# A change to a kernel

A Trainium2 kernel in raw Bass. Each change is traced through the code before it is run; then its result is given, and at the end why.

## The inputs

From the reference program:

~~~python
kernel_name = 'mk_macaron_d1_jaxref_r4_02c34a'
~~~

The reference program's inputs, by name, type and shape:

~~~text
L0_attn_x: float32 [8, 512, 256]
L0_attn_Wq: float32 [256, 256]
L0_attn_Wk: float32 [256, 256]
L0_attn_Wv: float32 [256, 256]
L0_attn_Wb: float32 [256, 4]
L0_attn_qc_w: float32 [256, 4]
L0_attn_kc_w: float32 [256, 4]
L0_attn_vc_w: float32 [256, 4]
L0_attn_fir_s: float32 [4, 64, 3]
L0_attn_fir_l: float32 [4, 64, 31]
L0_attn_gW1: float32 [1280, 128]
L0_attn_gb1: float32 [128]
L0_attn_gW2: float32 [128, 4]
L0_attn_gb2: float32 [4]
L0_attn_temp: float32 [4]
L0_attn_eps_floor: float32 [4, 4]
L0_attn_onorm_w: float32 [64]
L0_attn_Wo: float32 [256, 256]
L0_ffn_w1: float32 [256, 1024]
L0_ffn_b1: float32 [1024]
L0_ffn_w2: float32 [1024, 256]
L0_ffn_b2: float32 [256]
~~~

## The kernel

This version passes the check below. Parts that the changes do not touch are left out, as marked.

~~~python
from contextlib import ExitStack
import concourse.bass as bass
from concourse import mybir
F32 = mybir.dt.float32
F32R = mybir.dt.float32r
ALU = mybir.AluOpType
ACT = mybir.ActivationFunctionType
AX = mybir.AxisListType
SEQS, T, C = 8, 512, 256
P = 128
TILES = T // P
HALVES = C // P
HEADS, D = 4, 64
HID = 1024
KT = HID // P
CHUNK = 32
CPT = P // CHUNK
UNITS = TILES * HEADS
BR = 4
CONV = 4
GROUPS = C // 32
LONG, SHORT = 31, 3
TAPG = 8
# ... lines 24 to 26 left out
def macaron_kernel(nc, x, Wq, Wk, Wv, Wb, qc_w, kc_w, vc_w, fir_s, fir_l, gW1, gb1, gW2, gb2,
                   temp, eps_floor, onorm_w, Wo, w1, b1, w2, b2, out):
    ctx = ExitStack()
    with ctx:
        def sb(name, shape, dt=F32):
            return ctx.enter_context(nc.sbuf_tensor(name, shape, dt))
        def sem(name):
            return ctx.enter_context(nc.semaphore(name))
# ... lines 35 to 38 left out
        ident = sb("ident", [P, P])
# ... lines 40 to 49 left out
        wb_pad = sb("wb_pad", [P, HALVES, 32])
        conv_col = sb("conv_col", [P, 3, HALVES, CONV])
# ... lines 52 to 54 left out
        kq_sel = sb("kq_sel", [P, HALVES, 32])
        gb1_col = sb("gb1_col", [P, 1])
        w2g_pad = sb("w2g_pad", [P, 2, 32])
        temp_col, tinv_col, gb2_col, gbt_col = (sb(n, [P, 1]) for n in ("temp_col", "tinv_col", "gb2_col", "gbt_col"))
# ... lines 59 to 73 left out
        sq = arena[:, 5, :].rearrange("p (n t) -> p n t", n=2)
# ... lines 75 to 78 left out
        x_in = sb("x_in", [P, TILES, C])
# ... lines 80 to 86 left out
        h_f = sb("h_f", [P, 2, T])
        h_hi, h_lo = sb("h_hi", [P, RING, T], F32R), sb("h_lo", [P, RING, T], F32R)
        conv_acc = sb("conv_acc", [P, 2, T])
        qk_fm = sb("qk_fm", [P, HALVES, 2, T])
        v_fm = sb("v_fm", [P, HALVES, T])[:, :, :]
# ... lines 92 to 99 left out
        f_fm = sb("f_fm", [P, HEADS, T])
        rows_fm = sb("rows_fm", [96, T])
        rows_tok = sb("rows_tok", [P, 3, UNITS])
        nrm, inv = sb("nrm", [P, 2, UNITS]), sb("inv", [P, 2, UNITS])
        c1, c2n = sb("c1", [P, UNITS]), sb("c2n", [P, UNITS])
# ... lines 105 to 110 left out
        du = sb("du", [P, 2, HALVES, D])
        ms_tok, mx_tok = sb("ms_tok", [P, UNITS + HEADS, BR]), sb("mx_tok", [P, UNITS + HEADS, BR])
# ... lines 113 to 119 stand in the diff
        lmax, lsum, linv = (sb(n, [P, UNITS]) for n in ("lmax", "lsum", "linv"))
        mix_w = sb("mix_w", [P, UNITS, BR])
# ... lines 122 to 137 left out
        STATE = 7
        MERGE = [("y1", (5, 6)), ("x12", (0, 1)), ("t21", (7,)), ("y2", (5, 6)), ("xab", (0, 1))]
        RECUR = [("rec", (5, 6)), ("o", (0, 1) * TILES), ("state", (STATE,))]
# ... lines 141 to 164 stand in the diff
                self.i = None if mode == "head" else i
                self.j = 0 if mode == "head" else None if mode == "tail" else i + 1
                self.front, self.back = mode != "tail", mode != "head"
# ... lines 168 to 185 left out
        def claim(pe, at, what, k=0):
            b, uses, _ = content(at, what, k)
            pe.wait_ge(emptied[b], uses)
            return BANKS[b], filled[b]
        def where(at, what, k=0):
            b, _, _ = content(at, what, k)
            return BANKS[b], filled[b]
        def arrive(eng, at, what, k=0):
            b, _, fills = content(at, what, k)
            eng.wait_ge(filled[b], fills)
            return BANKS[b], emptied[b]
        def copied(eng, at, what, k=0):
            b, uses, _ = content(at, what, k)
            eng.wait_ge(emptied[b], uses + 1)
# ... lines 200 to 204 left out
        x_loaded = sem("x_loaded")
# ... lines 206 to 219 left out
        tap_made = sem("tap_made")
        conv_made = sem("conv_made")
        silu_made = sem("silu_made")
        v_stored = sem("v_stored")
        v_shifted = sem("v_shifted")
# ... lines 225 to 230 stand in the diff
        inverted = sem("inverted")
        t_stored, t_loaded = sem("t_stored"), sem("t_loaded")
# ... lines 233 to 239 left out
        s_made = sem("s_made")
        dl_made = sem("dl_made")
# ... lines 242 to 252 stand in the diff
        mix_squared = sem("mix_squared")
        onrm_made = sem("onrm_made")
        oroot_made = sem("oroot_made")
        norm_made = sem("norm_made")
        passed = sem("passed")
# ... lines 258 to 264 stand in the diff
        x_v = x.rearrange("b (t p) c -> b p t c", p=P)
        out_v = out.rearrange("b (t p) c -> b p t c", p=P)
# ... lines 267 to 274 left out
        def _(sp):
            sp.sem_inc(y_stored, 1)
            loads = 0
            def load(dst, src, **kw):
                nonlocal loads
                loads += 1
                sp.dma_start(dst, src, **kw).then_inc(c_loaded, 16)
            def load_x(n):
                src = x_v[n:n + 1] if isinstance(n, int) else x_v[bass.ds(n, 1)]
                sp.dma_start(x_in[:, :, :], src.rearrange("a p t c -> (a p) t c")).then_inc(x_loaded, 16)
# ... lines 285 to 325 left out
            sp.wait_ge(const_made, CONST_MADE)
            def one_pass(at):
                if at.front:
                    j = at.j
# ... lines 330 to 336 stand in the diff
                        sp.dma_start(v_shift[32 * s:32 * s + 32, :, PAD + s:PAD + T],
                                     v_dram.rearrange("h (g c) t -> c (h g) t", c=32)[:, :, 0:T - s]).then_inc(v_shifted, 16)
                    sp.wait_ge(l_made, j + 1)
                    sp.dma_start(l_dram.rearrange("c i u j -> (c i) u j"), l_tok[:, :, :]).then_inc(l_stored, 16)
                    sp.wait_ge(l_stored, 16 * j + 16)
# ... lines 342 to 344 left out
                    sp.wait_ge(inverted, INV_STEPS * j + INV_STEPS)
                    sp.dma_start(tt_dram.rearrange("c u j i -> (c u) j i"), l_turned[:, :, :]).then_inc(t_stored, 16)
                    sp.dma_start(t_dram.rearrange("c u i j -> (c u) i j"), l_inv[:, :, :]).then_inc(t_stored, 16)
                    sp.wait_ge(t_stored, 32 * j + 32)
# ... lines 349 to 351 left out
                    sp.wait_ge(fir_done, j + 1)
# ... lines 353 to 357 left out
                if at.back:
                    i = at.i
                    sp.wait_ge(y_made, 2 * i + 2)
                    dst = out_v[i:i + 1] if isinstance(i, int) else out_v[bass.ds(i, 1)]
# ... lines 362 to 457 left out
        def _(act):
            act.wait_ge(ffn_loaded, 4 * 16)
            def root(n, seq):
                act.wait_ge(var_made[n], seq + 1)
                act.activation(std[n], std[n], ACT.Sqrt).then_inc(std_made[n], 1)
            def high(at, n, seq, what):
                for h in range(HALVES):
                    bank, _ = arrive(act, at, what, h)
                    act.activation(xt_hi[:, h, :], bank, ACT.Copy).then_inc(xhi_made[n], 1)
            def gelu(at, f, seq, m):
                bank, read = arrive(act, at, ("upa", "upc")[f], m)
                if m >= 2:
                    act.wait_ge(h_split[f], KT * seq + m - 1)
                act.activation(h_f[:, m % 2, :], bank, ACT.Gelu, bias=b1_col[:, m:m + 1]).then_inc(read, 1)
            def out_of(at, what, k, dst, func=ACT.Copy, src=None, **kw):
                bank, read = arrive(act, at, what, k)
                act.activation(dst, bank if src is None else src(bank), func, **kw).then_inc(read, 1)
            def stat_square(at, n):
# ... lines 476 to 480 left out
                src = (dv_tok if n % 2 else f_tok)[:, us, :, :].rearrange("p u s d -> p (u s d)")
                act.activation(sq[:, n % 2, :], src, ACT.Square).then_inc(stat_squared, 1)
# ... lines 483 to 496 stand in the diff
                        gelu(at, 0, j, m)
                def du_copy(t):
                    act.wait_ge(du_ready, TILES * i + t + 1)
                    act.activation(du[:, :, :, :], psum[:, 5:7, 0:HALVES * D].rearrange("p a (h d) -> p a h d", h=HALVES),
                                   ACT.Copy).then_inc(du_made, 1)
                def s_copy(t):
                    act.wait_ge(s_ready, (TILES - 1) * i + t + 1)
                    act.activation(s_sb[:, :, :], BANKS[STATE][:, 0:HALVES * D].rearrange("p (h d) -> p h d", h=HALVES),
                                   ACT.Copy).then_inc(s_made, 1)
                def pairs(bank):
                    return bank.rearrange("p (u j) -> p u j", j=CHUNK)
                if at.back:
# ... lines 509 to 513 left out
                    out_of(at, "t21", 0, t_low[32:64, :, :, 0:CHUNK],
                           src=lambda b: b[32:64, :].rearrange("p (g u j) -> p g u j", g=2, j=CHUNK))
# ... lines 516 to 552 left out
                if at.front:
                    high(at, 1, j, "ln2")
# ... lines 555 to 592 stand in the diff
                    for h in range(2):
                        out_of(at, "fir", h, f_fm[:, h, :])
# ... lines 595 to 618 stand in the diff
                if at.next:
                    high(at, 0, j + 1, "next")
                if at.mode == "head":
# ... lines 622 to 628 left out
        def _(pe):
            pe.wait_ge(const_made, IDENT_MADE)
            def gate_sums(at):
                pe.wait_ge(const_made, CONST_MADE)
                pe.wait_ge(c_loaded, C_LOADED * 16)
                bank, full = claim(pe, at, "sums", 0)
# ... lines 635 to 638 left out
                last.then_inc(full, 1)
                bank, full = claim(pe, at, "sums", 1)
# ... lines 641 to 646 left out
            def turn(at, what, k, src):
                bank, full = claim(pe, at, what, k)
                for n in range(4):
                    last = pe.transpose(bank[:, P * n:P * n + P], src(n), ident[:, :])
                last.then_inc(full, 1)
# ... lines 652 to 655 left out
            def to_tok(at, what, src):
                for t in range(2):
                    turn(at, what, t, lambda n: src(n % 2)[:, P * (2 * t + n // 2):P * (2 * t + n // 2) + P])
# ... lines 659 to 662 left out
            def ffn_step(at, f, seq, n):
                kind, m, k = STEPS[n]
                up, outs = ("upa", "outa") if f == 0 else ("upc", "outc")
                if kind == "up":
                    bank, full = claim(pe, at, up, m) if k == 0 else where(at, up, m)
                    if m == 0 and k == 0 and f == 0:
                        pe.wait_ge(next_ready, seq + 1)
                    elif m == 0 and k == 0:
                        copied(pe, at, "ln3", 0)
                        copied(pe, at, "ln3", 1)
                    cols = slice(P * m, P * m + P)
                    last = product3(pe, bank, w1_hi[:, k, cols], w1_lo[:, k, cols], xt_hi[:, k, :], xt_lo[:, k, :],
                                    k == 0, k == HALVES - 1)
                    if k == HALVES - 1:
                        last.then_inc(full, 1)
                else:
                    if k == 0:
                        pe.wait_ge(h_split[f], KT * seq + m + 1)
                    bank, full = claim(pe, at, outs, k) if m == 0 else where(at, outs, k)
                    for t in (2 * k, 2 * k + 1):
                        last = product3(pe, bank[:, C * (t % 2):C * (t % 2) + C], h_hi[:, m % RING, P * t:P * t + P],
                                        h_lo[:, m % RING, P * t:P * t + P], w2_hi[:, m, :], w2_lo[:, m, :],
                                        m == 0 and t % 2 == 0, m == KT - 1, skip_group_check=True)
                    if m == KT - 1:
                        last.then_inc(full, 1)
                    elif k == 1:
                        last.then_inc(h_used[f], 1)
# ... lines 690 to 792 left out
            def projection(at, what, m, which):
                bank, full = claim(pe, at, what, m)
                cols = slice(P * m, P * m + P)
                for k in range(HALVES):
                    last = product3(pe, bank, wqkv_hi[:, which, k, cols], wqkv_lo[:, which, k, cols], xt_hi[:, k, :],
                                    xt_lo[:, k, :], k == 0, k == HALVES - 1)
                last.then_inc(full, 1)
            def gate_f(at, h):
                bank, _ = claim(pe, at, "gate", h)
                pe.matmul(bank, gate_w[:, h % 2, :], f_fm[:, h, :], start=True, stop=False)
            def gate_d(at, h):
                bank, _ = where(at, "gate", h)
                pe.matmul(bank, gate_w[:, 2, :], dv_fm[h], start=False, stop=False)
# ... lines 806 to 846 stand in the diff
                    t, half = u // HALVES, u % HALVES
                    for c in range(CPT):
                        cols = slice(P * t + CHUNK * c, P * t + CHUNK * c + CHUNK)
                        for b in range(2):
                            rows = slice(D * b, D * b + D)
                            last = pe.matmul(grams[b][0][32 * c:32 * c + 32, 32 * u:32 * u + 32], qk_fm[rows, half, 0, cols],
# ... lines 853 to 858 stand in the diff
                wide = what == "lhalf"
                for u in range(UNITS // 2):
                    t, half = u // HALVES, u % HALVES
                    for q in (1,) if wide else (0, 1):
# ... lines 863 to 865 left out
                        for p in range(2):
                            rows = slice(D * p, D * p + D)
                            last = pe.matmul(banks[p][0][D * q:D * q + D, width * u:width * u + width],
# ... lines 869 to 879 stand in the diff
                            group = 2 * (2 * a + p) + g
                            at_t = PAD if n == TAPG else 4 * n
                            last = pe.matmul(banks[p][0][col:col + 32, :], fir_w[:, group, n, :],
                                             v_shift[:, group, at_t:at_t + T], start=(n in (0, TAPG)), stop=(n >= TAPG - 1))
                        if n == TAPG - 1:
                            last.then_inc(banks[p][1], 1)
            def one_pass(at):
# ... lines 887 to 912 left out
                if at.front:
                    copied(pe, at, "ln2", 0)
# ... lines 915 to 922 stand in the diff
                    for n, src in enumerate((ms_tok, mx_tok)):
                        src = src[:, :, :].rearrange("p u s -> p (u s)")
                        for t in range(TILES):
                            last = pe.matmul(bank[32 * n:32 * n + 32, P * t:P * t + P],
# ... lines 927 to 966 stand in the diff
                    for b in range(2):
                        bank, full = claim(pe, at, "wo", b)
                        for t in (2 * b, 2 * b + 1):
                            for k in range(HALVES):
                                rows = slice(P * t, P * t + P)
                                last = product3(pe, bank[:, C * (t % 2):C * (t % 2) + C], xt_hi[:, k, rows], xt_lo[:, k, rows],
# ... lines 973 to 987 stand in the diff
                if at.back:
                    for n in range(pair_at, next_at):
# ... lines 990 to 1001 left out
        def _(dve):
# ... lines 1003 to 1046 left out
            def one_pass(at):
# ... lines 1048 to 1050 left out
                def link(ins):
                    nonlocal n
                    n += 1
                    ins.then_inc(dve_step, 1)
                    dve.wait_ge(dve_step, links + n)
                def stats(k, src):
                    for t in range(TILES):
                        last = dve.bn_stats(bn[:, t, :], src[:, t, :])
                    link(last)
                    dve.sem_inc(passed, 1)
                    for t in range(TILES):
                        last = dve.bn_aggr(mv[k][:, t, :], bn[:, t, :])
                    link(last)
                    dve.tensor_scalar(std[k], mv[k][:, :, 1], 1e-5, None, ALU.add).then_inc(var_made[k], 1)
# ... lines 1065 to 1071 left out
                def low(k, seq, what):
                    for h in range(HALVES):
                        bank, read = arrive(dve, at, what, h)
                        dve.wait_ge(xhi_made[k], 2 * seq + h + 1)
                        ins = dve.tensor_tensor(xt_lo[:, h, :], bank, xt_hi[:, h, :].bitcast(F32), ALU.subtract)
# ... lines 1077 to 1083 left out
                def split(f, seq, m):
                    copied(dve, at, ("upa", "upc")[f], m)
                    if m >= RING:
                        dve.wait_ge(h_used[f], (KT - 1) * seq + m - RING + 1)
                    link(dve.tensor_copy(h_hi[:, m % RING, :], h_f[:, m % 2, :]))
                    dve.tensor_tensor(h_lo[:, m % RING, :], h_f[:, m % 2, :], h_hi[:, m % RING, :].bitcast(F32),
                                      ALU.subtract).then_inc(h_split[f], 1)
                def residual(what, dst, base, made=None):
                    for b in range(2):
                        bank, read = arrive(dve, at, what, b)
                        two = slice(2 * b, 2 * b + 2)
                        link(dve.scalar_tensor_tensor(out=dst[:, two, :], in0=bank.rearrange("p (t c) -> p t c", t=2),
                                                      scalar=0.5, in1=base[:, two, :], op0=ALU.mult, op1=ALU.add))
# ... lines 1097 to 1104 stand in the diff
                        link(dve.scalar_tensor_tensor(out=acc[:, s:], in0=bank[:, 0:T - s], scalar=w[:, CONV - 1 - s:CONV - s],
                                                      in1=acc[:, s:], op0=ALU.mult, op1=ALU.add))
                    dve.sem_inc(read, 1)
                    dve.sem_inc(conv_made, 1)
                def stat_sum(n):
                    us, slots = slice(HEADS * (n // 2), HEADS * (n // 2) + HEADS), slice(2 * (n % 2), 2 * (n % 2) + 2)
                    dve.wait_ge(stat_squared, 2 * TILES * i + n + 1)
                    return dve.tensor_reduce(ms_tok[:, us, slots], sq[:, n % 2, :].rearrange("p (u s d) -> p u s d", s=2, d=D),
                                             AX.X, ALU.add).then_inc(stat_used, 1)
# ... lines 1114 to 1118 left out
                def max_of_f(t):
                    us = slice(HEADS * t, HEADS * t + HEADS)
                    dve.tensor_reduce(mx_tok[:, us, 0:2], f_tok[:, us, :, :], AX.X, ALU.max)
# ... lines 1122 to 1134 left out
                def delta_out(t):
                    reads = [arrive(dve, at, "o", 2 * t + p)[1] for p in range(2)]
                    us = slice(HEADS * t, HEADS * t + HEADS)
                    for p in range(2):
                        ins = dve.tensor_tensor(dv_tok[:, us, 0, :][:, p::2, :],
# ... lines 1140 to 1145 left out
                if at.back:
# ... lines 1147 to 1168 left out
                    stat_sum(2)
                    right_side(2)
# ... lines 1171 to 1176 stand in the diff
                    stat_sum(3)
                else:
                    dve.wait_ge(x_loaded, 16)
# ... lines 1180 to 1217 left out
                if at.front:
                    low(1, j, "ln2")
                    if not at.back:
# ... lines 1221 to 1236 stand in the diff
                    for p in range(2):
# ... lines 1238 to 1256 stand in the diff
                        bank, read = arrive(dve, at, "gram", b)
                        shape = [P, UNITS // 2, CHUNK]
                        link(dve.tensor_tensor(l_tok[:, b::2, :], bank[:, 0:UNITS // 2 * CHUNK].rearrange("p (u j) -> p u j", j=CHUNK),
                                               c2n[:, b::2].unsqueeze(2).broadcast_to(shape), ALU.mult))
# ... lines 1261 to 1266 stand in the diff
                        if what == "lhalf":
                            dve.tensor_tensor(l_half[:, :, p::2, :], bank[D:P, :].rearrange("p (g u j) -> p g u j", g=2, j=D),
                                              c2n[D:P, :].rearrange("p (g u) -> p g u", g=2)[:, :, p::2].unsqueeze(3)
                                              .broadcast_to([D, 2, UNITS // 4, D]), ALU.mult).then_inc(read, 1)
                        else:
                            dve.tensor_tensor(l_pair[:, p::2, :], bank[:, 0:UNITS // 2 * CHUNK].rearrange("p (u j) -> p u j", j=CHUNK),
                                              c2n[:, p::2].unsqueeze(2).broadcast_to([P, UNITS // 2, CHUNK]),
                                              ALU.mult).then_inc(read, 1)
# ... lines 1275 to 1298 stand in the diff
                    dve.sem_inc(read, 1)
                    link(dve.tensor_reduce(lmax[:, :], lg[:, :, :], AX.X, ALU.max))
# ... lines 1301 to 1311 left out
                    for src, s in ((f_tok, 0), (dv_tok, 2)):
                        link(dve.tensor_tensor(src[:, :, :, :], src[:, :, :, :],
# ... lines 1314 to 1322 stand in the diff
                    dve.tensor_scalar(onrm[:, :], oss[:, :], 1.0 / D, 1e-5, ALU.mult, ALU.add).then_inc(onrm_made, 1)
# ... lines 1324 to 1330 stand in the diff
                        two = slice(2 * b, 2 * b + 2)
                        link(dve.tensor_tensor(x2_tok[:, two, :], bank.rearrange("p (t c) -> p t c", t=2), x2_tok[:, two, :],
                                               ALU.add))
# ... lines 1334 to 1350 stand in the diff
                    for m in range(5, KT):
                        split(1, i, m)
# ... lines 1353 to 1377 left out
~~~

## The check

Each version is built for the chip and then run in the instruction-level simulator with its race detector on. The run must end, and the outputs must be finite and agree with the reference within bounds. A version can fail by a data race, a semaphore race, a deadlock, NaN or inf, wrong values, a read of memory that it has not written, or a refusal by the build. The simulator fills memory that was never written with NaN and refuses most reads of bytes that still belong to an earlier tile.

## Change 1, to the kernel above

~~~diff
--- before.py
+++ after.py
@@ -113,7 +113,7 @@
         stat_fm = sb("stat_fm", [P, T])
         lg_fm = stat_fm
         hid_fm = sb("hid_fm", [P, T])
-        pre = h_f
+        pre = f_fm
         hm = sb("hm", [P, 2, T])
         rhs_tok = hm[:, 0, 0:HEADS * D].rearrange("p (a h d) -> p a h d", a=2, h=HALVES)
         lg = sb("lg", [P, UNITS, BR])
@@ -141,24 +141,27 @@
         FFN_A = [("upa", (2, 3) + (2,) * (KT - 2)), ("outa", (3, 4))]
         STATS = [("dv_t", (3, 4, 0, 1)), ("gate", (7, 2, 5, 6))]
         LN2 = [("ln2", (4, 0))]
+        V = [("v", (1, 3))]
         STAT = [("stat", (4,))]
-        QKV = [("k", (1, 3)), ("q", (0, 4)), ("v", (1, 3)), ("hidden", (4,))]
-        K_Q = [("k_t", (7, 2)), ("rows", (0,)), ("at", (7, 2) * 2), ("rows_t", (0,)), ("gram", (7, 2))]
-        LOGIT = [("logit", (1,)), ("logit_t", (1,))]
-        FIR = [("fir", (3, 5, 6, 4))]
-        MIX = [("mix_t", (0, 1)), ("wo", (7, 2))]
-        V_T = [("v_t", (3, 5)), ("f_t", (6, 4, 0, 1))]
-        FFN_C = [("ln3", (3, 5)), ("upc", (5, 7) * (KT // 2)), ("outc", (4, 1))]
-        NEXT = [("next", (3, 2))]
-        L_OFF = [("lhalf", (6, 0)), ("lpair", (6, 0))]
+        K = [("k", (0, 1)), ("hidden", (4,)), ("rows", (3,)), ("gram", (0, 1)), ("rows_t", (3,)), ("q", (4, 7)), ("k_t", (2, 5))]
+        LOGIT = [("logit", (6,)), ("logit_t", (3,))]
+        FIR = [("fir", (0, 1, 2, 5))]
+        MIX = [("mix_t", (3, 6))]
+        V_T = [("v_t", (0, 1)), ("f_t", (2, 5, 4, 7))]
+        WO = [("wo", (3, 6))]
+        Q = [("lhalf", (0, 1)), ("rows_q", (2,)), ("rows_qt", (5,)), ("at", (4, 7) * 2)]
+        FFN_C = [("ln3", (3, 6)), ("upc", (2, 3) * (KT // 2)), ("outc", (5, 6))]
+        L_OFF = [("lpair", (0, 1))]
+        NEXT = [("next", (0, 1))]
         first = [("next", (2, 6)), ("upa", (2, 0) * (KT // 2)), ("outa", (3, 4)), ("sums", (5, 1))]
-        front = [LN2, QKV, K_Q, FIR, V_T, L_OFF]
-        back = [MERGE, RECUR, STATS, STAT, LOGIT, MIX, FFN_C]
-        both = [MERGE, RECUR, FFN_A, STATS, LN2, STAT, QKV, K_Q, LOGIT, FIR, MIX, V_T, L_OFF, FFN_C]
+        front = [LN2, V, K, FIR, V_T, Q, L_OFF]
+        back = [MERGE, RECUR, STATS, STAT, LOGIT, MIX, WO, FFN_C]
+        both = [MERGE, RECUR, FFN_A, STATS, LN2, V, STAT, K, LOGIT, FIR, MIX, V_T, WO, Q, FFN_C, L_OFF]
         ORDER = {"head": sum(front + [NEXT], first), "body": sum(both + [NEXT], []),
                  "last": sum(both, []), "tail": sum(back, [])}
         ORDER = {m: [(w, k, b) for w, bs in o for k, b in enumerate(bs)] for m, o in ORDER.items()}
         QUIET = ("rec", "state")
+        KQV = (2, 0, 1)
         class Pass:
             def __init__(self, mode, i=None):
                 self.mode = mode
@@ -225,6 +228,8 @@
         kq_squared = sem("kq_squared")
         rows_made = sem("rows_made")
         nrm_made = sem("nrm_made")
+        qnrm_made = sem("qnrm_made")
+        qroot_made = sem("qroot_made")
         kqroot_made = sem("kqroot_made")
         l_made = sem("l_made")
         l_stored, l_loaded = sem("l_stored"), sem("l_loaded")
@@ -242,11 +247,9 @@
         stat_squared = sem("stat_squared")
         stat_used = sem("stat_used")
         max_made = sem("max_made")
-        mean_made = sem("mean_made")
         stat_made = sem("stat_made")
         pre_made = sem("pre_made")
         hm_made = sem("hm_made")
-        hm_used = sem("hm_used")
         lshift_made = sem("lshift_made")
         exp_made = sem("exp_made")
         mix_made = sem("mix_made")
@@ -258,7 +261,7 @@
         dve_step = sem("dve_step")
         INV_STEPS = 2 * (CHUNK - 2) + 2
         T_LOADS = CPT + 2 * (CPT - 1)
-        DVE_STEPS = {"head": 47, "body": 80, "last": 75, "tail": 38}
+        DVE_STEPS = {"head": 48, "body": 81, "last": 76, "tail": 38}
         CONST_MADE, C_LOADED, SETUP_DVE = 57, 57, 30
         ZEROED, IDENT_MADE = 5, 7
         SETUP_FFN, SETUP_LARGE = 5, 24
@@ -330,7 +333,7 @@
                     if at.next:
                         sp.wait_ge(x1_made, 2 * j + 2)
                         load_x(j + 1)
-                    sp.wait_ge(silu_made, 6 * j + 6)
+                    sp.wait_ge(silu_made, 6 * j + 2)
                     sp.dma_start(v_dram.rearrange("h p t -> p h t"), v_fm).then_inc(v_stored, 16)
                     sp.wait_ge(v_stored, 16 * j + 16)
                     for s in range(CONV):
@@ -483,14 +486,14 @@
             def one_pass(at):
                 i, j = at.i, at.j
                 def tap(m):
-                    bank, _ = arrive(act, at, "kqv"[m // 2], m % 2)
+                    bank, _ = arrive(act, at, "vkq"[m // 2], m % 2)
                     if m >= 2:
                         act.wait_ge(silu_made, 6 * j + m - 1)
                     act.activation(conv_acc[:, m % 2, :], bank, ACT.Identity,
-                                   scale=conv_col[:, m // 2, m % 2, CONV - 1:CONV]).then_inc(tap_made, 1)
+                                   scale=conv_col[:, KQV[m // 2], m % 2, CONV - 1:CONV]).then_inc(tap_made, 1)
                 def silu(m):
                     act.wait_ge(conv_made, 6 * j + m + 1)
-                    dst = qk_fm[:, m % 2, m // 2, :] if m < 4 else v_fm[:, m % 2, :]
+                    dst = qk_fm[:, m % 2, m // 2 - 1, :] if m >= 2 else v_fm[:, m % 2, :]
                     act.activation(dst, conv_acc[:, m % 2, :], ACT.Silu).then_inc(silu_made, 1)
                 def front_gelu(m):
                     if at.front:
@@ -555,38 +558,38 @@
                     if not at.back:
                         act.wait_ge(c_loaded, C_LOADED * 16)
                     tap(0)
+                if at.back:
+                    bank, read = arrive(act, at, "stat")
+                    act.activation(stat_fm[32:64, :], bank[32:64, :], ACT.Copy)
+                    act.activation(stat_fm[0:32, :], bank[0:32, :], ACT.Sqrt, scale=1.0 / D).then_inc(read, 1)
+                if at.front:
                     tap(1)
-                if at.back:
-                    act.wait_ge(mean_made, i + 1)
-                    act.activation(stat_fm[0:32, :], stat_fm[0:32, :], ACT.Sqrt).then_inc(stat_made, 1)
-                if at.front:
-                    for m in range(4):
-                        silu(m)
-                        tap(m + 2)
+                    silu(0)
+                    tap(2)
+                    silu(1)
+                    tap(3)
+                    out_of(at, "hidden", 0, hid_fm[:, :])
+                    silu(2)
+                    silu(3)
                     act.wait_ge(silu_made, 6 * j + 4)
-                    for n in range(4):
-                        dst = sq[:, n % 2, :] if n < 2 else hm[:, n % 2, :]
-                        act.activation(dst, qk_fm[:, n % 2, n // 2, :], ACT.Square).then_inc(kq_squared, 1)
-                    silu(4)
+                    for h in range(HALVES):
+                        act.activation(sq[:, h, :], qk_fm[:, h, 0, :], ACT.Square).then_inc(kq_squared, 1)
+                    rows, read = arrive(act, at, "rows")
+                    act.activation(rows_fm[0:32, :], rows[0:32, :], ACT.Copy)
+                    act.activation(rows_fm[32:64, :], rows[32:64, :], ACT.Sigmoid).then_inc(read, 1)
+                    act.wait_ge(nrm_made, j + 1)
+                    act.activation(nrm[:, 0, :], nrm[:, 0, :], ACT.Sqrt).then_inc(kqroot_made, 1)
+                    tap(4)
+                    tap(5)
+                if at.back:
+                    for h in range(HEADS):
+                        act.wait_ge(pre_made, HEADS * i + h + 1)
+                        act.activation(pre[:, h, :], pre[:, h, :], ACT.Gelu, bias=gb1_col[:, 0:1]).then_inc(hm_made, 1)
+                if at.front:
                     for t in range(2):
                         out_of(at, "k_t", t, arena[:, 0, 512 * t:512 * t + 512])
-                    silu(5)
-                    rows, read = arrive(act, at, "rows")
-                    act.activation(rows_fm[0:64, :], rows[0:64, :], ACT.Copy)
-                    act.activation(rows_fm[64:96, :], rows[64:96, :], ACT.Sigmoid).then_inc(read, 1)
-                    act.wait_ge(nrm_made, j + 1)
-                    act.activation(nrm[:, :, :], nrm[:, :, :], ACT.Sqrt).then_inc(kqroot_made, 1)
-                if at.back:
-                    for h in range(HEADS):
-                        act.wait_ge(pre_made, HEADS * i + h + 1)
-                        if h >= 2:
-                            act.wait_ge(hm_used, (HEADS - 1) * i + h - 1)
-                        act.activation(hm[:, h % 2, :], pre[:, h % 2, :], ACT.Gelu, bias=gb1_col[:, 0:1]).then_inc(hm_made, 1)
-                if at.front:
-                    out_of(at, "hidden", 0, hid_fm[:, :])
                 if at.back:
                     out_of(at, "logit", 0, lg_fm[:, :], ACT.Identity, bias=gbt_col[:, 0:1], scale=tinv_col[:, 0:1])
-                if at.back:
                     act.wait_ge(lshift_made, i + 1)
                     act.activation(lg[:, :, :], lg[:, :, :], ACT.Exp).then_inc(exp_made, 1)
                 if at.front:
@@ -595,24 +598,35 @@
                 if at.back:
                     act.wait_ge(mix_made, i + 1)
                     act.activation(sq_u, f_tok[:, :, 0, :], ACT.Square).then_inc(mix_squared, 1)
-                if at.back:
                     act.wait_ge(onrm_made, i + 1)
                     act.activation(onrm[:, :], onrm[:, :], ACT.Sqrt).then_inc(oroot_made, 1)
-                if at.next:
-                    root(0, j + 1)
-                if at.back:
-                    high(at, 3, i, "mix_t")
                 if at.front:
                     for h in range(2, HEADS):
                         out_of(at, "fir", h, f_fm[:, h, :])
                     act.sem_inc(fir_done, 1)
+                if at.back:
+                    high(at, 3, i, "mix_t")
+                if at.front:
+                    silu(4)
+                    silu(5)
                     for b in range(2):
                         out_of(at, "v_t", b, dv_tok[:, 8 * b:8 * b + 8, 1, :], src=lambda k: k.rearrange("p (u d) -> p u d", d=D))
                     for t in range(TILES):
                         out_of(at, "f_t", t, f_tok[:, HEADS * t:HEADS * t + HEADS, :, :],
                                src=lambda k: k.rearrange("p (u s d) -> p u s d", s=2, d=D))
+                    act.wait_ge(silu_made, 6 * j + 6)
+                    for h in range(HALVES):
+                        act.activation(sq[:, h, :], qk_fm[:, h, 1, :], ACT.Square).then_inc(kq_squared, 1)
+                if at.next:
+                    root(0, j + 1)
+                if at.front:
+                    out_of(at, "rows_q", 0, rows_fm[64:96, :], src=lambda b: b[64:96, :])
                 if at.back:
                     root(2, i)
+                if at.front:
+                    act.wait_ge(qnrm_made, j + 1)
+                    act.activation(nrm[:, 1, :], nrm[:, 1, :], ACT.Sqrt).then_inc(qroot_made, 1)
+                if at.back:
                     high(at, 2, i, "ln3")
                     for m in range(KT):
                         gelu(at, 1, i, m)
@@ -806,41 +820,18 @@
             def gate_stats(at, h):
                 bank, full = where(at, "gate", h)
                 pe.matmul(bank, gate_st[:, h, :], stat_fm[0:64, :], start=False, stop=True).then_inc(full, 1)
-            def k_and_q(at):
+            def k_rows(at):
                 j = at.j
-                pe.wait_ge(silu_made, 6 * j + 4)
-                to_tok(at, "k_t", lambda h: qk_fm[:, h, 0, :])
                 bank, full = claim(pe, at, "rows")
                 for k in range(HALVES):
                     for n, part in enumerate((xt_hi, xt_lo)):
-                        pe.matmul(bank[64:96, :], wb_pad[:, k, :], part[:, k, :].bitcast(F32), start=(k + n == 0),
+                        pe.matmul(bank[32:64, :], wb_pad[:, k, :], part[:, k, :].bitcast(F32), start=(k + n == 0),
                                   stop=(k + n == 2))
-                for n in range(4):
-                    pe.wait_ge(kq_squared, 4 * j + n + 1)
-                    rows = slice(32 * (n // 2), 32 * (n // 2) + 32)
-                    squares = sq[:, n % 2, :] if n < 2 else hm[:, n % 2, :]
-                    last = pe.matmul(bank[rows, :], kq_sel[:, n % 2, :], squares, start=(n % 2 == 0), stop=(n % 2 == 1),
+                for h in range(HALVES):
+                    pe.wait_ge(kq_squared, 4 * j + h + 1)
+                    last = pe.matmul(bank[0:32, :], kq_sel[:, h, :], sq[:, h, :], start=(h == 0), stop=(h == 1),
                                      skip_group_check=True)
                 last.then_inc(full, 1)
-                def attend(r):
-                    banks = [claim(pe, at, "at", 2 * r + p) for p in range(2)]
-                    pe.sem_inc(passed, 1)
-                    for n in range(4):
-                        t, half = 2 * r + n // 2, n % 2
-                        toks = slice(P * t, P * t + P)
-                        for p in range(2):
-                            rows = slice(D * p, D * p + D)
-                            last = pe.matmul(banks[p][0][:, P * n:P * n + P], qk_fm[rows, half, 0, toks], qk_fm[rows, half, 1, toks],
-                                             start=True, stop=True)
-                            if n == 3:
-                                last.then_inc(banks[p][1], 1)
-                attend(0)
-                copied(pe, at, "rows")
-                bank, full = claim(pe, at, "rows_t")
-                for t in range(TILES):
-                    last = pe.transpose(bank[:, 96 * t:96 * t + 96], rows_fm[:, P * t:P * t + P], ident[0:96, 0:96])
-                last.then_inc(full, 1)
-                attend(1)
                 grams = [claim(pe, at, "gram", b) for b in range(2)]
                 pe.sem_inc(passed, 1)
                 for u in range(UNITS // 2):
@@ -853,6 +844,35 @@
                                              qk_fm[rows, half, 0, cols], start=True, stop=True)
                             if u == UNITS // 2 - 1 and c == CPT - 1:
                                 last.then_inc(grams[b][1], 1)
+                copied(pe, at, "rows")
+                bank, full = claim(pe, at, "rows_t")
+                for t in range(TILES):
+                    last = pe.transpose(bank[:, 64 * t:64 * t + 64], rows_fm[0:64, P * t:P * t + P], ident[0:64, 0:64])
+                last.then_inc(full, 1)
+            def q_rows(at):
+                bank, full = claim(pe, at, "rows_q")
+                for h in range(HALVES):
+                    pe.wait_ge(kq_squared, 4 * at.j + 2 + h + 1)
+                    last = pe.matmul(bank[64:96, :], kq_sel[:, h, :], sq[:, h, :], start=(h == 0), stop=(h == 1))
+                last.then_inc(full, 1)
+            def q_rows_turn(at):
+                copied(pe, at, "rows_q")
+                bank, full = claim(pe, at, "rows_qt")
+                for t in range(TILES):
+                    last = pe.transpose(bank[:, 32 * t:32 * t + 32], rows_fm[64:96, P * t:P * t + P], ident[64:96, 64:96])
+                last.then_inc(full, 1)
+            def attend(at, r):
+                banks = [claim(pe, at, "at", 2 * r + p) for p in range(2)]
+                pe.sem_inc(passed, 1)
+                for n in range(4):
+                    t, half = 2 * r + n // 2, n % 2
+                    toks = slice(P * t, P * t + P)
+                    for p in range(2):
+                        rows = slice(D * p, D * p + D)
+                        last = pe.matmul(banks[p][0][:, P * n:P * n + P], qk_fm[rows, half, 0, toks], qk_fm[rows, half, 1, toks],
+                                         start=True, stop=True)
+                        if n == 3:
+                            last.then_inc(banks[p][1], 1)
             def off_diagonal(at, what):
                 banks = [claim(pe, at, what, p) for p in range(2)]
                 pe.sem_inc(passed, 1)
@@ -869,11 +889,9 @@
                                              qk_fm[rows, half, 0, later], qk_fm[rows, half, 0, sooner], start=True, stop=True)
                             if u == UNITS // 2 - 1 and q == 1:
                                 last.then_inc(banks[p][1], 1)
-            def firs(at, a, between=None):
+            def firs(at, a):
                 banks = [claim(pe, at, "fir", 2 * a + p) for p in range(2)]
                 for n in [TAPG] + list(range(TAPG)):
-                    if n == 4 and between:
-                        between()
                     for p in range(2):
                         for g in range(2):
                             col = D * (p if n == TAPG else 1 - p) + 32 * g
@@ -915,8 +933,7 @@
                     copied(pe, at, "ln2", 1)
                     if not at.back:
                         pe.wait_ge(setup_dve, SETUP_LARGE)
-                    for m in range(2):
-                        projection(at, "k", m, 0)
+                    projection(at, "v", 0, 2)
                 if at.back:
                     pe.wait_ge(max_made, i + 1)
                     bank, full = claim(pe, at, "stat")
@@ -927,40 +944,45 @@
                                              src[:, BR * HEADS * t:BR * HEADS * t + 32], ident[:, :], start=True, stop=True)
                     last.then_inc(full, 1)
                 if at.front:
+                    projection(at, "v", 1, 2)
                     for m in range(2):
-                        projection(at, "q", m, 1)
+                        projection(at, "k", m, 0)
                 if at.back:
                     pe.wait_ge(stat_made, i + 1)
                     for h in range(HEADS):
                         gate_stats(at, h)
                 if at.front:
-                    for m in range(2):
-                        projection(at, "v", m, 2)
                     bank, full = claim(pe, at, "hidden")
                     for k in range(HALVES):
                         last = product3(pe, bank, wh_hi[:, k, :], wh_lo[:, k, :], xt_hi[:, k, :], xt_lo[:, k, :],
                                         k == 0, k == HALVES - 1)
                     last.then_inc(full, 1)
-                    k_and_q(at)
+                    k_rows(at)
+                    for m in range(2):
+                        projection(at, "q", m, 1)
+                    to_tok(at, "k_t", lambda h: qk_fm[:, h, 0, :])
                 if at.back:
                     bank, full = claim(pe, at, "logit")
                     for h in range(HEADS):
                         pe.wait_ge(hm_made, HEADS * i + h + 1)
-                        last = pe.matmul(bank[32 * h:32 * h + 32, :], w2g_pad[:, h % 2, :], hm[:, h % 2, :],
+                        last = pe.matmul(bank[32 * h:32 * h + 32, :], w2g_pad[:, h % 2, :], pre[:, h, :],
                                          start=True, stop=True)
-                        last.then_inc(hm_used if h < HEADS - 1 else full, 1)
+                    last.then_inc(full, 1)
                     copied(pe, at, "logit")
                     turn(at, "logit_t", 0, lambda t: lg_fm[:, P * t:P * t + P])
-                def mix_to_fm():
+                if at.front:
+                    pe.wait_ge(v_shifted, 64 * j + 64)
+                    firs(at, 0)
+                    firs(at, 1)
+                if at.back:
                     pe.wait_ge(norm_made, i + 1)
                     for h in range(HALVES):
                         turn(at, "mix_t", h, lambda t: xn_tok[:, t, P * h:P * h + P])
                 if at.front:
-                    pe.wait_ge(v_shifted, 64 * j + 64)
-                    firs(at, 0)
-                    firs(at, 1, between=mix_to_fm if at.back else None)
-                else:
-                    mix_to_fm()
+                    to_tok(at, "v_t", lambda h: v_fm[:, h, :])
+                    copied(pe, at, "fir", HEADS - 1)
+                    for t in range(TILES):
+                        turn(at, "f_t", t, lambda h: f_fm[:, h, P * t:P * t + P])
                 if at.back:
                     copied(pe, at, "mix_t", 0)
                     copied(pe, at, "mix_t", 1)
@@ -973,15 +995,20 @@
                                                 wo_hi[:, k, :], wo_lo[:, k, :], k == 0, k == HALVES - 1)
                         last.then_inc(full, 1)
                 if at.front:
-                    to_tok(at, "v_t", lambda h: v_fm[:, h, :])
-                    copied(pe, at, "fir", HEADS - 1)
-                    for t in range(TILES):
-                        turn(at, "f_t", t, lambda h: f_fm[:, h, P * t:P * t + P])
+                    q_rows(at)
                     off_diagonal(at, "lhalf")
-                pair_at, next_at = 18, len(STEPS) - 4
+                    q_rows_turn(at)
+                    pe.wait_ge(silu_made, 6 * j + 6)
+                    attend(at, 0)
+                attend_at, pair_at, next_at = 8, 18, len(STEPS) - 4
                 if at.back:
                     turn_rows(at, "ln3", xn_made[2], i + 1)
-                    for n in range(pair_at):
+                    for n in range(attend_at):
+                        ffn_step(at, 1, i, n)
+                if at.front:
+                    attend(at, 1)
+                if at.back:
+                    for n in range(attend_at, pair_at):
                         ffn_step(at, 1, i, n)
                 if at.front:
                     off_diagonal(at, "lpair")
@@ -1097,8 +1124,8 @@
                         dve.sem_inc(read, 1)
                         dve.sem_inc(made, 1)
                 def conv(m):
-                    bank, read = arrive(dve, at, "kqv"[m // 2], m % 2)
-                    w = conv_col[:, m // 2, m % 2, :]
+                    bank, read = arrive(dve, at, "vkq"[m // 2], m % 2)
+                    w = conv_col[:, KQV[m // 2], m % 2, :]
                     acc = conv_acc[:, m % 2, :]
                     dve.wait_ge(tap_made, 6 * j + m + 1)
                     for s in range(1, CONV):
@@ -1171,6 +1198,7 @@
                     front_split(6)
                     max_of_d(1)
                     max_of_f(2)
+                    max_of_f(3)
                     delta_out(2)
                     front_split(7)
                     right_side(3)
@@ -1221,16 +1249,13 @@
                         gate_weights(at)
                         assert setup == SETUP_DVE, ("SETUP_DVE", setup)
                 if at.back:
-                    max_of_f(3)
                     stat_sum(6)
                     stat_sum(7)
                     dve.wait_ge(stat_used, 2 * TILES * i + 2 * TILES)
                     dve.sem_inc(max_made, 1)
                 def hidden(h):
                     bank, read = arrive(dve, at, "gate", h)
-                    if h >= 2:
-                        dve.wait_ge(hm_made, HEADS * i + h - 1)
-                    link(dve.tensor_tensor(pre[:, h % 2, :], bank, hid_fm[:, :], ALU.add))
+                    link(dve.tensor_tensor(pre[:, h, :], bank, hid_fm[:, :], ALU.add))
                     dve.sem_inc(read, 1)
                     dve.sem_inc(pre_made, 1)
                 def attend(r):
@@ -1238,19 +1263,17 @@
                         bank, read = arrive(dve, at, "at", 2 * r + p)
                         dve.tensor_tensor(at_tok[:, 8 * r + p:8 * r + 8:2, :], bank.rearrange("p (n i) -> p n i", n=4),
                                           up_incl[:, :].unsqueeze(1).broadcast_to([P, 4, P]), ALU.mult).then_inc(read, 1)
-                def k_q_rows():
-                    attend(0)
+                def k_rows():
                     bank, read = arrive(dve, at, "rows_t")
-                    for r in range(3):
+                    for r in range(2):
                         ins = dve.tensor_copy(rows_tok[:, r, :].rearrange("p (t h) -> p t h", t=TILES),
-                                              bank[:, 0:TILES * 96].rearrange("p (t r h) -> p t r h", t=TILES, r=3)[:, :, r, 0:HEADS])
+                                              bank[:, 0:TILES * 64].rearrange("p (t r h) -> p t r h", t=TILES, r=2)[:, :, r, 0:HEADS])
                     link(ins)
                     dve.sem_inc(read, 1)
-                    dve.tensor_scalar(nrm[:, :, :], rows_tok[:, 0:2, :], 1e-6, None, ALU.add).then_inc(nrm_made, 1)
-                    attend(1)
+                    dve.tensor_scalar(nrm[:, 0, :], rows_tok[:, 0, :], 1e-6, None, ALU.add).then_inc(nrm_made, 1)
                     dve.wait_ge(kqroot_made, j + 1)
-                    link(dve.reciprocal(inv[:, :, :], nrm[:, :, :]))
-                    link(dve.tensor_tensor(c1[:, :], rows_tok[:, 2, :], inv[:, 0, :], ALU.mult))
+                    link(dve.reciprocal(inv[:, 0, :], nrm[:, 0, :]))
+                    link(dve.tensor_tensor(c1[:, :], rows_tok[:, 1, :], inv[:, 0, :], ALU.mult))
                     link(dve.scalar_tensor_tensor(out=c2n[:, :], in0=c1[:, :], scalar=-1.0, in1=inv[:, 0, :],
                                                   op0=ALU.mult, op1=ALU.mult))
                     for b in range(2):
@@ -1261,6 +1284,15 @@
                         dve.sem_inc(read, 1)
                     dve.tensor_tensor(l_tok[:, :, :], l_tok[:, :, :],
                                       low_strict[:, :].unsqueeze(1).broadcast_to([P, UNITS, CHUNK]), ALU.mult).then_inc(l_made, 1)
+                def q_rows():
+                    bank, read = arrive(dve, at, "rows_qt")
+                    link(dve.tensor_copy(rows_tok[:, 2, :].rearrange("p (t h) -> p t h", t=TILES),
+                                         bank[:, 0:TILES * 32].rearrange("p (t h) -> p t h", t=TILES)[:, :, 0:HEADS]))
+                    dve.sem_inc(read, 1)
+                    dve.tensor_scalar(nrm[:, 1, :], rows_tok[:, 2, :], 1e-6, None, ALU.add).then_inc(qnrm_made, 1)
+                def q_inverse():
+                    dve.wait_ge(qroot_made, j + 1)
+                    dve.reciprocal(inv[:, 1, :], nrm[:, 1, :])
                 def off_diagonal(what):
                     for p in range(2):
                         bank, read = arrive(dve, at, what, p)
@@ -1275,24 +1307,19 @@
                 if at.front:
                     conv(0)
                 if at.back:
-                    bank, read = arrive(dve, at, "stat")
-                    dve.tensor_copy(stat_fm[32:64, :], bank[32:64, :])
-                    link(dve.tensor_scalar(stat_fm[0:32, :], bank[0:32, :], 1.0 / D, 1e-8, ALU.mult, ALU.max))
-                    dve.sem_inc(read, 1)
-                    dve.sem_inc(mean_made, 1)
+                    copied(dve, at, "stat")
+                    link(dve.tensor_scalar(stat_fm[0:32, :], stat_fm[0:32, :], 1e-4, None, ALU.max))
+                    dve.sem_inc(stat_made, 1)
                 if at.front:
                     for m in range(1, 4):
                         conv(m)
                 if at.back:
-                    hidden(0)
-                    hidden(1)
-                if at.front:
+                    for h in range(HEADS):
+                        hidden(h)
+                if at.front:
+                    k_rows()
                     conv(4)
-                    conv(5)
-                    k_q_rows()
-                if at.back:
-                    hidden(2)
-                    hidden(3)
+                if at.back:
                     bank, read = arrive(dve, at, "logit_t")
                     link(dve.tensor_copy(lg[:, :, :].rearrange("p (t h) b -> p t h b", t=TILES),
                                          bank.rearrange("p (t h b) -> p t h b", t=TILES, h=HEADS)[:, :, :, 0:BR]))
@@ -1314,9 +1341,6 @@
                                                mix_w[:, :, s:s + 2].unsqueeze(3).broadcast_to([P, UNITS, 2, D]), ALU.mult))
                     link(dve.tensor_tensor(f_tok[:, :, :, :], f_tok[:, :, :, :], dv_tok[:, :, :, :], ALU.add))
                     dve.tensor_tensor(f_tok[:, :, 0, :], f_tok[:, :, 0, :], f_tok[:, :, 1, :], ALU.add).then_inc(mix_made, 1)
-                if at.next:
-                    dve.wait_ge(x_loaded, 16 * j + 32)
-                    stats(0, x_in)
                 if at.back:
                     dve.wait_ge(mix_squared, i + 1)
                     link(dve.tensor_reduce(oss[:, :], sq_u, AX.X, ALU.add))
@@ -1324,7 +1348,14 @@
                     dve.wait_ge(oroot_made, i + 1)
                     link(dve.reciprocal(oinv[:, :], onrm[:, :]))
                     dve.tensor_tensor(xn_u, f_tok[:, :, 0, :], per_row(oinv[:, :], D), ALU.mult).then_inc(norm_made, 1)
+                if at.front:
+                    conv(5)
+                if at.back:
                     low(3, i, "mix_t")
+                if at.next:
+                    dve.wait_ge(x_loaded, 16 * j + 32)
+                    stats(0, x_in)
+                if at.back:
                     dve.wait_ge(x2_begun, i + 1)
                     for b in range(2):
                         bank, read = arrive(dve, at, "wo", b)
@@ -1334,17 +1365,29 @@
                         dve.sem_inc(read, 1)
                     stats(2, x2_tok)
                     normalise(2, i, x2_tok)
+                if at.front:
+                    q_rows()
+                if at.back:
                     low(2, i, "ln3")
+                if at.back:
+                    split(1, i, 0)
+                if at.front:
+                    attend(0)
+                    q_inverse()
+                if at.back:
+                    split(1, i, 1)
                 if at.next:
                     normalise(0, j + 1, x_in)
                 if at.back:
-                    for m in range(3):
-                        split(1, i, m)
+                    split(1, i, 2)
                 if at.front:
                     off_diagonal("lhalf")
                 if at.back:
-                    for m in range(3, 5):
-                        split(1, i, m)
+                    split(1, i, 3)
+                if at.front:
+                    attend(1)
+                if at.back:
+                    split(1, i, 4)
                 if at.front:
                     off_diagonal("lpair")
                 if at.back:
~~~

### Trace

1. The diff, hunk by hunk.
- `pre` becomes an alias of `f_fm` (four heads) instead of `h_f`.
- The bank tables and `ORDER` are rewritten. V is projected first, q late, and `rows_q`/`rows_qt` are new. `KQV = (2, 0, 1)` is added.
- `qnrm_made` and `qroot_made` are added; `mean_made` and `hm_used` are removed. `DVE_STEPS` rises by 1 for head, body and last.
- SP stores v after `silu_made` 6j+2.
- ACT: the order of taps and silus changes, the stat copy moves here, the root now reads the bank, the `hidden` copy moves up, rows are split, and gelu works in place.
- PE: `k_rows`, `q_rows`, `q_rows_turn` and `attend` are separated, and the projections are reordered.
- DVE: `conv` indices, `max_of_f(3)` earlier, four `hidden` calls in a row, `k_rows`, `q_rows` and `q_inverse`.

2. Does the bank order in the body agree with PE's claims? Bank 0 on PE: ln2[1], k0, gram0, fir0, v_t0, lhalf0, lpair0, next0. The table gives the same. Bank 3: v1, rows, rows_t, logit_t, mix_t0, wo0, ln3[0], odd `upc`. Bank 4: ln2[0], stat, hidden, q0, f_t[2], at[0], at[2]. Bank 5: gate[2], k_t1, fir3, f_t1, rows_qt, outc0. Bank 7: gate[0], q1, f_t[3], at[1], at[3]. Banks 1, 2 and 6 also agree, so the counts line up with the order of use.

3. Is `DVE_STEPS` right? `k_rows` links the copy, reciprocal, c1, c2n and two grams, which is 6 as before. `q_rows` adds one link and `q_inverse` none. The stat block keeps one, and four `hidden` calls still make four. Front passes gain 1: 47→48, 80→81, 75→76; the tail stays at 38. The numbers agree.

4. Does the v/k/q reindexing hold? Tap m=0 reads bank `"vkq"[0]` and scale `conv_col[:, KQV[0]=2, 0]`, the v column. m=2 uses column 0 (k) and m=4 column 1 (q). `silu(2)` writes `qk_fm[:, 0, 0]`, `silu(4)` writes `qk_fm[:, 0, 1]`, and `silu(0)` writes `v_fm`. SP therefore needs only 6j+2. This is consistent.

5. Are the rows indices consistent? PE puts k sums in 0:32 and beta in 32:64; the transposes write 64 columns per tile, and `rows_tok` 0 is k, 1 is beta. `c1` reads `rows_tok[:, 1]`. The q row goes through partitions 64:96 with `ident[64:96, 64:96]`, which keeps both operands on the same row tile. The q matmul has M=32 at output partition 64, a legal column tile as the Trainium skill's TensorE page describes. Any other reader of `rows_tok` would be in lines left out.

6. Does the stat path still order? ACT copies `bank[32:64]`, then writes the root of `bank[0:32]`/64 and increments `read`; the ACT queue is strict FIFO per the Trainium skill's PSUM page. DVE does `copied(dve, at, "stat")`, clamps at 1e-4 (the root of 1e-8), links, and raises `stat_made`; PE waits `stat_made` at i+1. Values and order hold.

7. Is the alias `pre = f_fm` safe? `gate_f` reads `f_fm[:, h]` before `gate_stats` fills the bank, and `hidden(h)` waits for that fill before writing `pre[:, h]`. Gelu waits `pre_made`, and the logit matmul waits `hm_made`. The fir copies into `f_fm` on ACT wait for `fir`, whose matmuls follow the logit matmuls on PE, which complete in program order. The alias is ordered.

8. Is `max_of_f(3)` too early? `stat_sum(2)` has already waited `stat_squared` at 8i+3, and those squares run on ACT after the previous pass's `f_t` copies. The data is there.

9. Whose `hid_fm` does `hidden(h)` read? PE makes the bank `hidden` under `if at.front:` from `xt_hi`/`xt_lo` of ln2, sequence j. In a body pass j = i+1. DVE's `hidden(h)` runs under `if at.back:` with `pre_made` counted as `HEADS * i + h + 1`, and adds the gate of sequence i. The head has only the writer and the tail only the reader, so a pass must read the `hid_fm` that the pass before wrote. In the body, all four reads must precede ACT's new write.

10. Does any line keep that order? In the removed code ACT's `out_of(at, "hidden", 0, hid_fm[:, :])` came after the loop with `act.wait_ge(pre_made, HEADS * i + h + 1)` for h = 0..3. After four waits every DVE read of `hid_fm` was complete. In the new code the same call stands between `tap(3)` and `silu(2)`, before that loop. The waits remain, but later in ACT's queue.

11. Which waits does ACT pass before the moved write? For i=0, j=1: `tap(0)`; the stat fill; `tap(1)`; `silu(0)` waits `conv_made` 7; `tap(2)` waits `silu_made` 7; `silu(1)` waits `conv_made` 8; `tap(3)` waits `silu_made` 8; then `arrive` on bank 4 for `hidden`. The highest DVE progress implied is `conv(1)`. DVE's order is `conv(1)`, `conv(2)`, `conv(3)`, then the four `hidden` calls, so none of the reads is implied.

12. Could PE's fill of `hidden` imply it? PE claims bank 4, emptied by the stat copy on ACT. Ahead of it stand `stat_made`, raised by DVE before `conv(1)`, and bank 1 for k1, emptied by `conv(0)`. Nothing there depends on `hidden(0)`. PE's waits for bank 7, emptied by `hidden(0)`, come only with `q`, after the `hidden` matmuls.

13. Does DVE perhaps read before in practice? `conv(3)` on DVE must wait for `tap_made` 6j+4, which `tap(3)` raises. ACT's next instruction is the copy into `hid_fm`, while DVE still has `conv(3)` to do, three linked steps, before `hidden(0)`. So ACT's write can overlap the reads or land first with sequence i+1's values. The read and the write of `hid_fm` are on different engines with no semaphore between them; the Trainium skill's architecture page calls unsynchronised concurrent access a real hazard. Every body pass and `last` meets it.

14. Does anything stop the run earlier? In the head there is no back half, so the conflict is absent. Following the body: `rows` waits for squares from `silu(2)` and `silu(3)`; `q` waits for bank 7, freed by `hidden(0)`; `tap(4)` follows `kqroot_made`, whose `nrm_made` follows `rows_t`; gelu follows with `pre_made` already reachable; `conv(5)` precedes `silu(5)`. No cycle appears in these printed lines.

15. Weighing. The reindexing, bank tables, step totals and `pre` alias close. The moved `hidden` copy leaves ACT's write to `hid_fm` unordered with DVE's four reads on every schedule from the first body pass. It would also give wrong gate values, but the run has the race detector on, which meets the unordered pair before outputs are compared. The forecast is a data race on `hid_fm`.

Verdict before the run: it fails with a data race (chance of passing: 4 in 100).

### Result

The version failed with a data race.

~~~text
RaceCondition: Single-core race (core 0)
READ(hid_fm) without proper synchronization with prior op WRITE(hid_fm) which is Activation instruction #95, but this READ is only synchronized with Activation instructions through #94.
Prior Instruction I-1327 : ACT Activation wait:S[filled4]>=R[Activation_tmp_1324] out=[dt.float32@hid_fm_set:[[512, 128], [1, 512]]] in=[dt.float32@psum_set+2048:[[4096, 128], [1, 512]], 0, 1, 0] func=ActivationFunctionType.Copy  update:S[emptied4]++1
Current Instruction I-5922 : DVE TensorTensor wait:S[filled7]>=R[DVE_tmp_5919] out=[dt.float32@f_fm_set:[[2048, 128], [1, 512]]] in=[dt.float32@psum_set+3584:[[4096, 128], [1, 512]], dt.float32@hid_fm_set:[[512, 128], [1, 512]]] op=AluOpType.add  update:S[dve_step]++1
~~~

## Trying a fix

Steps 9 to 13 found this fault: Activation instruction #95, I-1327 on `filled4`, is the moved write of `hid_fm`; DVE's I-5922 on `filled7` is `hidden(0)`. The repair makes that write wait for all four `pre_made` counts, leaving bank 4 free before `q`.

~~~diff
--- before.py
+++ after.py
@@ -569,4 +569,6 @@
                     silu(1)
                     tap(3)
+                    if at.back:
+                        act.wait_ge(pre_made, HEADS * i + HEADS)
                     out_of(at, "hidden", 0, hid_fm[:, :])
                     silu(2)
~~~

Each `hidden(h)` is linked before it raises `pre_made`, so the wait orders all four reads before the write. A cycle is the new risk: DVE needs only `tap(3)` and gate banks that PE fills before `hidden`, all ahead of the wait, and `tap(4)` still finds `q` free to follow. No link count changes. A second race hidden behind this one, perhaps in left-out lines, remains possible but looks less likely than a pass. Chance of passing: 80 in 100.

The patched version passed the check.

The run confirms that the added `pre_made` wait ends the race with no deadlock; it was not run on a chip. It cures the fault and keeps the change's order. It gives up an overlap: `silu(2)`, `silu(3)` and the k squares queue behind all four `hidden` calls. The copy could instead stand just before `tap(4)`, where ACT's `nrm_made` wait already follows those DVE calls; no run tested that.

## Why change 1 failed

A buffer that one engine reads may be overwritten by another only after a wait, at the write or earlier in the writer's queue, that covers every read of its earlier contents. The rule comes from the engines' separate instruction streams: the queue order of one says nothing of the other. Before the change, ACT's own gelu waits stood ahead of the copy and covered the reads.

A chip could return wrong values: the code lets the new sequence's values land before the reads, and the architecture page calls unsynchronised concurrent access a real hazard.

The trace in hindsight. The forecast was right, by the right cause; steps 9 to 13 decided it and hold.

Steps 5 and 8 leaned on left-out lines: other readers of `rows_tok`, and the squares' place on ACT. The first result left open the rest of the body after the race. The patched version, with the same bank tables, runs to the end, which bears out step 14's absence of a cycle for that version, its added wait included, and shows no second fault behind the race.

To carry over. When a copy into a buffer carried from one pass to the next is moved earlier on its engine, check that the waits which stand before its new place still prove the previous contents read.
